# A change to a kernel

A Trainium2 kernel in Tile for eight cores. Each change is traced through the code before it is run; then its result is given, and at the end why.

## The inputs

From the reference program:

~~~python
kernel_name = 'mk_seq_preln_d1_jaxref_r8_46ca5b'
~~~

The reference program's inputs, by name, type and shape, before any split over the cores:

~~~text
L0_attn_x: bfloat16 [8, 512, 128]
L0_attn_Wk: bfloat16 [128, 128]
L0_attn_bk: bfloat16 [128]
L0_attn_Wv: bfloat16 [128, 512]
L0_attn_bv: bfloat16 [512]
L0_attn_Wf: bfloat16 [512, 128]
L0_attn_bf: bfloat16 [128]
L0_ffn_w_q: bfloat16 [128, 512]
L0_ffn_w_k: bfloat16 [128, 512]
L0_ffn_w_gate: bfloat16 [128, 64]
L0_ffn_value_experts: bfloat16 [8, 8, 128, 64]
L0_ffn_output_experts: bfloat16 [8, 8, 64, 128]
~~~

## The kernel

This version passes the check below.

~~~python
from concourse import mybir
F32 = mybir.dt.float32
BF = mybir.dt.bfloat16
HF = mybir.dt.float16
ALU = mybir.AluOpType
ACT = mybir.ActivationFunctionType
AX = mybir.AxisListType
def input_shard_spec():
    return {"L0_attn_x": (("core_a", "core_b", "hbm"), None, None)}
def kernel(tc, ins, outs):
    nc = tc.nc
    out = outs[0]
    x_d = ins["L0_attn_x"]
    NT = 4
    gdram = [nc.dram_tensor(f"gate_rows{t}", [64, 128], BF) for t in range(NT)]
    from contextlib import ExitStack
    with ExitStack() as es:
        cst = es.enter_context(tc.sbuf_pool(name="cst", bufs=1))
        per = es.enter_context(tc.sbuf_pool(name="per", bufs=1))
        gp = es.enter_context(tc.sbuf_pool(name="gp", bufs=2))
        g1p = es.enter_context(tc.sbuf_pool(name="g1p", bufs=1))
        wk = es.enter_context(tc.sbuf_pool(name="wk", bufs=2))
        pp = es.enter_context(tc.sbuf_pool(name="pp", bufs=6))
        ps_sc = es.enter_context(tc.psum_pool(name="ps_sc", bufs=2))
        ps_one = es.enter_context(tc.psum_pool(name="ps_one", bufs=1))
        ps_py = es.enter_context(tc.psum_pool(name="ps_py", bufs=4))
        xb = cst.tile([128, NT, 128], BF, name="xb")
        nc.sync.dma_start(out=xb[:, 0, :], in_=x_d[0, 0:128, :])
        nc.sync.dma_start(out=xb[:, 1:NT, :], in_=x_d[0, 128:512, :].rearrange("(t p) d -> p t d", p=128))
        Wk = cst.tile([128, 128], BF, name="Wk")
        nc.scalar.dma_start(out=Wk[:], in_=ins["L0_attn_Wk"][:, :])
        Wv = cst.tile([128, 512], BF, name="Wv")
        nc.sync.dma_start(out=Wv[:], in_=ins["L0_attn_Wv"][:, :])
        bias = cst.tile([128, 768], BF, name="bias")
        nc.vector.memset(bias[:], 0.0)
        nc.scalar.dma_start(out=bias[0:1, 0:128], in_=ins["L0_attn_bk"][:].unsqueeze(0))
        nc.scalar.dma_start(out=bias[0:1, 128:640], in_=ins["L0_attn_bv"][:].unsqueeze(0))
        nc.scalar.dma_start(out=bias[0:1, 640:768], in_=ins["L0_attn_bf"][:].unsqueeze(0))
        e0 = cst.tile([128, 128], BF, name="e0")
        nc.vector.memset(e0[:], 0.0)
        nc.vector.memset(e0[0:1, :], 1.0)
        Wf = cst.tile([128, 4, 128], BF, name="Wf")
        nc.sync.dma_start(out=Wf[:], in_=ins["L0_attn_Wf"][:, :].rearrange("(c p) d -> p c d", p=128))
        Wf32 = cst.tile([128, 4, 128], F32, name="Wf32")
        Wg = cst.tile([128, 64], BF, name="Wg")
        nc.sync.dma_start(out=Wg[:], in_=ins["L0_ffn_w_gate"][:, :])
        Wq2 = cst.tile([128, 512], BF, name="Wq2")
        nc.sync.dma_start(out=Wq2[:], in_=ins["L0_ffn_w_q"][:, :])
        Wk2 = cst.tile([128, 512], BF, name="Wk2")
        nc.sync.dma_start(out=Wk2[:], in_=ins["L0_ffn_w_k"][:, :])
        VE = cst.tile([128, 8, 8, 64], BF, name="VE")
        for e in range(8):
            nc.sync.dma_start(out=VE[:, :, e, :], in_=ins["L0_ffn_value_experts"][e, :, :, :].rearrange("h d k -> d h k"))
        OE = cst.tile([128, 4, 8, 128], BF, name="OE")
        for h in range(8):
            nc.sync.dma_start(
                out=OE[64 * (h % 2) : 64 * (h % 2) + 64, h // 2, :, :],
                in_=ins["L0_ffn_output_experts"][:, h, :, :].rearrange("e k d -> k e d"),
            )
        ones_f = cst.tile([128, 128], F32, name="ones_f")
        nc.vector.memset(ones_f[:], 1.0)
        id_f = cst.tile([128, 128], F32, name="id_f")
        nc.gpsimd.affine_select(
            out=id_f[:], in_=ones_f[:], pattern=[[-1, 128]], compare_op=ALU.is_equal, fill=0.0, base=0, channel_multiplier=1
        )
        id_h = cst.tile([128, 128], HF, name="id_h")
        nc.vector.tensor_copy(id_h[:], id_f[:])
        id_b = cst.tile([128, 128], BF, name="id_b")
        nc.vector.tensor_copy(id_b[:], id_f[:])
        neg4 = cst.tile([128, 4, 128], BF, name="neg4")
        nc.vector.memset(neg4[:].rearrange("p a q -> p (a q)"), 0.0)
        nc.gpsimd.affine_select(
            out=neg4[:], in_=neg4[:], pattern=[[0, 4], [1, 128]], compare_op=ALU.is_ge, fill=-1e30, base=0, channel_multiplier=-1
        )
        mhalf = cst.tile([128, NT], F32, name="mhalf")
        nc.vector.memset(mhalf[:], -0.5)
        QM = [per.tile([128, 4, 4, 128], HF, name=f"QM{t}") for t in range(NT)]
        qM2 = [per.tile([128, 4, 2, 128], BF, name=f"qM2_{t}") for t in range(NT)]
        nc.vector.memset(QM[0][:].rearrange("p s j q -> p (s j q)").bitcast(F32), 0.0)
        KT = per.tile([128, NT, 4, 128], HF, name='KT')
        Qx = [per.tile([128, 16, 4, 8], HF, name=f"Qx{t}") for t in range(NT)]
        Kx = [per.tile([128, 16, 4, 8], HF, name=f"Kx{t}") for t in range(NT)]
        Vh = [per.tile([128, 16, 33], BF, name=f"Vh{t}") for t in range(NT)]
        Vl = [per.tile([128, 16, 32], BF, name=f"Vl{t}") for t in range(NT)]
        V2 = [per.tile([128, 8, 65], BF, name=f"V2_{t}") for t in range(NT)]
        def zero_pads(t):
            if t > 0:
                nc.gpsimd.memset(QM[t][:].rearrange("p s j q -> p (s j q)").bitcast(F32), 0.0)
            nc.gpsimd.memset(qM2[t][:].rearrange("p c j q -> p (c j q)").bitcast(F32), 0.0)
        def pads(t):
            nc.gpsimd.memset(Qx[t][:, :, 3, :], 0.0)
            nc.gpsimd.memset(Kx[t][:, :, 3, :], 0.0)
            nc.gpsimd.memset(Vh[t][:, :, 32:33], 1.0)
            nc.gpsimd.memset(V2[t][:, :, 64:65], 1.0)
        pads(0)
        kT2 = [per.tile([128, 4, 128], BF, name=f"kT2_{t}") for t in range(NT)]
        x2T_ = [per.tile([128, 2, 128], HF, name=f"x2T{t}") for t in range(NT)]
        gm_ = [per.tile([128, 8, 8], BF, name=f"gm{t}") for t in range(NT)]
        gmB = [None] * NT
        gmX = [[] for _ in range(NT)]
        xx1 = [per.tile([128, 128], F32, name=f"xx1_{t}") for t in range(NT)]
        xn = [per.tile([128, 128], F32, name=f"xn{t}") for t in range(NT)]
        own = [per.tile([128, 128], BF, name=f"own{t}") for t in range(NT)]
        every = [per.tile([128, 8, 128], BF, name=f"every{t}") for t in range(NT)]
        def rstd_of(var, n, tag):
            ve = wk.tile([128, n], F32, name=f"ve_{tag}", tag=f"ve_{tag}")
            nc.vector.tensor_scalar(ve[:], var, 1e-5, None, op0=ALU.add)
            r = wk.tile([128, n], F32, name=f"r_{tag}", tag=f"r_{tag}")
            nc.gpsimd.tensor_tensor(r[:], ve[:], mhalf[:, 0:n], op=ALU.pow)
            return r
        mv1 = per.tile([128, NT, 2], F32, name="mv1")
        def ln1(ts):
            for t in ts:
                st = wk.tile([128, 6], F32, name="st", tag="st")
                nc.vector.bn_stats(st[:], xb[:, t, :])
                nc.vector.bn_aggr(mv1[:, t, :], st[:])
            return rstd_of(mv1[:, ts[0] : ts[-1] + 1, 1], len(ts), f"ln1{ts[0]}")
        def prologue(t, r1):
            x1 = wk.tile([128, 128], F32, name="x1", tag="x1")
            nc.vector.tensor_scalar(x1[:], xb[:, t, :], mv1[:, t, 0:1], r1, op0=ALU.subtract, op1=ALU.mult)
            nc.gpsimd.tensor_tensor(xx1[t][:], x1[:], xb[:, t, :], op=ALU.add)
            qx = Qx[t][:]
            xs = wk.tile([128, 2, 128], HF, name="xs", tag="xs")
            nc.vector.tensor_copy(xs[:, 0, :], x1[:])
            nc.vector.tensor_tensor(xs[:, 1, :], x1[:], xs[:, 0, :], op=ALU.subtract)
            xhv = xs[:, 0, :].rearrange("p (h d) -> p h d", d=8)
            cp = nc.vector.tensor_copy if t == 0 else nc.gpsimd.tensor_copy
            cp(qx[:, :, 0:2, :], xhv.unsqueeze(2).to_broadcast([128, 16, 2, 8]))
            cp(qx[:, :, 2, :], xs[:, 1, :].rearrange("p (h d) -> p h d", d=8))
            yield
            pt = ps_py.tile([128, 2, 128], HF, name="pt", tag="py")
            nc.tensor.transpose(pt[:, 0, :], xs[:, 0, :], id_h[:])
            nc.tensor.transpose(pt[:, 1, :], xs[:, 1, :], id_h[:])
            x1T = wk.tile([128, 2, 128], HF, name="x1T", tag="x1T")
            nc.scalar.copy(x1T[:], pt[:])
            yield
            qs = qx.rearrange("p (s j) a d -> p s (j a d)", s=4)
            pq = ps_py.tile([128, 4, 128], HF, name="pq", tag="py")
            for s in range(4):
                nc.tensor.transpose(pq[:, s, :], qs[:, s, :], id_h[:])
            if t < 2:
                for j in range(4):
                    (nc.scalar.copy if j % 2 else nc.vector.tensor_copy)(QM[t][32 * j : 32 * j + 32, :, j, :], pq[32 * j : 32 * j + 32, :, :])
            else:
                QT = wk.tile([128, 4, 128], HF, name="QT", tag="QT")
                nc.scalar.copy(QT[:], pq[:])
                for j in range(4):
                    nc.sync.dma_start(out=QM[t][32 * j : 32 * j + 32, :, j, :], in_=QT[32 * j : 32 * j + 32, :, :])
            yield
            pk = ps_py.tile([128, 128], F32, name="pk", tag="py")
            nc.tensor.matmul(pk[:], x1T[:, 0, :], Wk[:], start=True, stop=False)
            nc.tensor.matmul(pk[:], x1T[:, 1, :], Wk[:], start=False, stop=False)
            nc.tensor.matmul(pk[:], e0[:], bias[:, 0:128], start=False, stop=True)
            kx = Kx[t][:]
            pkv = pk[:].rearrange("p (h d) -> p h d", d=8)
            nc.vector.tensor_copy(kx[:, :, 0:4:2, :], pkv.unsqueeze(2).to_broadcast([128, 16, 2, 8]))
            nc.vector.tensor_tensor(kx[:, :, 1, :], pkv, kx[:, :, 0, :], op=ALU.subtract)
            yield
            pv = ps_py.tile([128, 512], F32, name="pv", tag="py")
            nc.tensor.matmul(pv[:], x1T[:, 0, :], Wv[:], start=True, stop=False)
            nc.tensor.matmul(pv[:], x1T[:, 1, :], Wv[:], start=False, stop=False)
            nc.tensor.matmul(pv[:], e0[:], bias[:, 128:640], start=False, stop=True)
            pvv = pv[:].rearrange("p (h d) -> p h d", d=32)
            nc.scalar.copy(Vh[t][:, :, 0:32], pvv)
            nc.vector.tensor_tensor(Vl[t][:], pvv, Vh[t][:, :, 0:32], op=ALU.subtract)
            yield
            ks = kx.rearrange("p (s j) a d -> p s (j a d)", s=4)
            pk2 = ps_py.tile([128, 4, 128], HF, name="pk2", tag="py")
            for s in range(4):
                nc.tensor.transpose(pk2[:, s, :], ks[:, s, :], id_h[:])
            nc.vector.tensor_copy(KT[:, t, :, :], pk2[:])
            yield
        cnt = [0]
        def attn1_units(t):
            kbs = [t] + list(range(t))
            out_ = []
            for u in range(2):
                st = {}
                for i, kb in enumerate(kbs):
                    for ss in range(2):
                        out_.append((t, u, st, kb, 2 * u + ss, ss, i == 0 and ss == 0, i == len(kbs) - 1, i == len(kbs) - 1 and ss == 1))
            return out_
        P = {}
        def sc_exp(n, unit):
            t, u, st, kb, s_, ss, first, lastkb, fin = unit
            sc = ps_sc.tile([128, 4, 128], F32, name="sc", tag="sc")
            nc.tensor.matmul(sc[:], KT[:, kb, s_, :], QM[t][:, s_, :, :], start=True, stop=kb != t)
            if kb == t:
                nc.tensor.matmul(sc[:], id_b[:], neg4[:], start=False, stop=True)
            p = pp.tile([128, 4, 128], F32, name="p", tag="p")
            nc.scalar.activation(p[:], sc[:], ACT.Exp)
            hi = p[:].bitcast(BF).rearrange("p h (q two) -> p h q two", two=2)[:, :, :, 1]
            lo = pp.tile([128, 4, 128], BF, name="lo", tag="lo")
            eng = nc.gpsimd if n % 5 in (1, 3) else nc.vector
            eng.tensor_tensor(lo[:], p[:], hi, op=ALU.subtract)
            P[n] = (hi, lo)
        def pv_unit(n, unit):
            t, u, st, kb, s_, ss, first, lastkb, fin = unit
            hi, lo = P.pop(n)
            if first:
                st["acc"] = ps_one.tile([128, 8, 33], F32, name="acc", tag="acc1")
            acc = st["acc"]
            for j in range(4):
                h = 4 * s_ + j
                a = 4 * ss + j
                nc.tensor.matmul(acc[:, a, :], hi[:, j, :], Vh[kb][:, h, :], start=first and j == 0, stop=False, skip_group_check=True)
                nc.tensor.matmul(acc[:, a, 0:32], hi[:, j, :], Vl[kb][:, h, :], start=False, stop=False, skip_group_check=True)
            for j in range(4):
                h = 4 * s_ + j
                a = 4 * ss + j
                nc.tensor.matmul(acc[:, a, :], lo[:, j, :], Vh[kb][:, h, :], start=False, stop=lastkb, skip_group_check=True)
            if fin:
                rs = wk.tile([128, 8], F32, name="rs", tag="rs")
                nc.vector.reciprocal(rs[:], acc[:, :, 32])
                nc.vector.tensor_tensor(
                    o1[:, t, 8 * u : 8 * u + 8, :], acc[:, :, 0:32], rs[:].unsqueeze(2).to_broadcast([128, 8, 32]), op=ALU.mult
                )
        def gelu(o1, n):
            g = g1p.tile([128, n, 4, 128], F32, name="g", tag=f"g{n}")
            nc.scalar.activation(g[:].rearrange("p t c n -> p (t c n)"), o1.rearrange("p t h d -> p (t h d)"), ACT.Gelu)
            return g
        def post1(t, g):
            pg = ps_py.tile([128, 4, 128], F32, name="pg", tag="py")
            for c in range(4):
                nc.tensor.transpose(pg[:, c, :], g[:, c, :], id_f[:])
            gT = wk.tile([128, 4, 128], F32, name="gT", tag="gT")
            nc.scalar.copy(gT[:], pg[:])
            yield
            pw = ps_py.tile([128, 128], F32, name="pw", tag="py")
            nc.tensor.matmul(pw[:], e0[:], bias[:, 640:768], start=True, stop=False)
            for c in range(4):
                nc.tensor.matmul(pw[:], gT[:, c, :], Wf32[:, c, :], start=False, stop=c == 3)
            nc.vector.tensor_tensor(xn[t][:], pw[:], xx1[t][:], op=ALU.add)
            yield
        def gates(t):
            st = wk.tile([128, 6], F32, name="st2", tag="st")
            nc.vector.bn_stats(st[:], xn[t][:])
            mv = wk.tile([128, 2], F32, name="mv2", tag="mv2")
            nc.vector.bn_aggr(mv[:], st[:])
            r = rstd_of(mv[:, 1:2], 1, "ln2")
            x2 = wk.tile([128, 128], F32, name="x2", tag="x2")
            nc.vector.tensor_scalar(x2[:], xn[t][:], mv[:, 0:1], r[:], op0=ALU.subtract, op1=ALU.mult)
            x2s = wk.tile([128, 2, 128], HF, name="x2s", tag="x2s")
            nc.vector.tensor_copy(x2s[:, 0, :], x2[:])
            nc.vector.tensor_tensor(x2s[:, 1, :], x2[:], x2s[:, 0, :], op=ALU.subtract)
            yield
            yield
            pt = ps_py.tile([128, 2, 128], HF, name="pt2", tag="py")
            nc.tensor.transpose(pt[:, 0, :], x2s[:, 0, :], id_h[:])
            nc.tensor.transpose(pt[:, 1, :], x2s[:, 1, :], id_h[:])
            x2T = x2T_[t]
            nc.vector.tensor_copy(x2T[:], pt[:])
            yield
            pl = ps_py.tile([128, 8, 8], F32, name="pl", tag="py")
            plf = pl[:].rearrange("p h e -> p (h e)")
            nc.tensor.matmul(plf, x2T[:, 0, :], Wg[:], start=True, stop=False)
            nc.tensor.matmul(plf, x2T[:, 1, :], Wg[:], start=False, stop=True)
            lmax = wk.tile([128, 8], F32, name="lmax", tag="lmax")
            nc.vector.tensor_reduce(lmax[:], pl[:], axis=AX.X, op=ALU.max)
            oh = wk.tile([128, 8, 8], F32, name="oh", tag="oh")
            nc.vector.tensor_tensor(oh[:], pl[:], lmax[:].unsqueeze(2).to_broadcast([128, 8, 8]), op=ALU.is_equal)
            th = wk.tile([128, 8], F32, name="th", tag="th")
            nc.scalar.activation(th[:], lmax[:], ACT.Tanh, scale=0.5)
            gt = wk.tile([128, 8], F32, name="gt", tag="gt")
            nc.vector.tensor_scalar(gt[:], th[:], 0.5, 0.5, op0=ALU.mult, op1=ALU.add)
            gm = gm_[t]
            nc.vector.tensor_tensor(gm[:], oh[:], gt[:].unsqueeze(2).to_broadcast([128, 8, 8]), op=ALU.mult)
            yield
            yield
            pgm = ps_py.tile([64, 128], BF, name="pgm", tag="py")
            nc.tensor.transpose(pgm[:], gm[:].rearrange("p h e -> p (h e)"), id_b[:])
            gmT = wk.tile([64, 128], BF, name="gmT", tag="gmT")
            nc.vector.tensor_copy(gmT[:], pgm[:])
            nc.sync.dma_start(out=gdram[t][:, :], in_=gmT[:])
            gmB[t] = gp.tile([128, 4, 8, 128], BF, name=f"gmB{t}", tag="gmB")
            for h2 in range(2):
                src = gdram[t][:, :].rearrange("(hp two e) n -> two hp (e n)", two=2, e=8)[h2, :, :]
                nc.sync.dma_start(
                    out=gmB[t][64 * h2 : 64 * h2 + 64, :, :, :].rearrange("p hp e n -> p hp (e n)"), in_=src.partition_broadcast(64)
                )
            yield
        def values(t):
            x2T = x2T_[t]
            for W in (Wq2, Wk2):
                pq = ps_py.tile([128, 4, 128], F32, name="pq2", tag="py")
                for c in range(4):
                    nc.tensor.matmul(pq[:, c, :], W[:, 128 * c : 128 * c + 128], x2T[:, 0, :], start=True, stop=True)
                if W is Wk2:
                    nc.scalar.copy(kT2[t][:], pq[:])
                else:
                    nc.scalar.copy(qM2[t][0:64, :, 0, :], pq[0:64, :, :])
                    nc.vector.tensor_copy(qM2[t][64:128, :, 1, :], pq[64:128, :, :])
                yield
            gmv = lambda h: gm_[t][:, h, :].unsqueeze(1).to_broadcast([128, 64, 8])
            va = None
            G = [None, None]
            for i in range(11):
                if i < 8:
                    h = i
                    if h % 4 == 0:
                        G[h // 4] = wk.tile([128, 4, 64, 8], BF, name="G", tag="G")
                    py = ps_py.tile([128, 64, 8], F32, name="py", tag="py")
                    nc.tensor.matmul(py[:], x2T[:, 0, :], VE[:, h, :, :].rearrange("p e k -> p k e"), start=True, stop=True)
                    Gh = G[h // 4][:, h % 4, :, :]
                    if h in (2, 3, 6):
                        nc.vector.tensor_tensor(Gh, py[:], gmv(h), op=ALU.mult)
                    else:
                        Y = wk.tile([128, 64, 8], BF, name="Y", tag="Y")
                        nc.scalar.copy(Y[:], py[:])
                        (nc.gpsimd if h in (0, 4) else nc.vector).tensor_tensor(Gh, Y[:], gmv(h), op=ALU.mult)
                if i in (6, 10):
                    hg = i // 8
                    if va is None:
                        va = ps_py.tile([128, 8, 64], F32, name="va", tag="py")
                    for e in range(8):
                        nc.tensor.matmul(
                            va[:, 4 * hg : 4 * hg + 4, :], id_b[:], G[hg][:, :, :, e], start=hg == 0 and e == 0, stop=e == 7, skip_group_check=True
                        )
                yield
            nc.scalar.copy(V2[t][:, :, 0:64], va[:])
            yield
        def attn2(t):
            units = [(u, kb) for u in range(2) for kb in range(t + 1)]
            ps = {}
            acc = None
            L = 2
            for n in range(len(units) + L):
                if n < len(units):
                    u, kb = units[n]
                    sc = ps_sc.tile([128, 4, 128], F32, name="sc2", tag="sc")
                    for c_ in range(2):
                        c = 2 * u + c_
                        nc.tensor.matmul(sc[:, 2 * c_ : 2 * c_ + 2, :], kT2[kb][:, c, :], qM2[t][:, c, :, :], start=c_ == 0, stop=True, skip_group_check=True)
                    p = pp.tile([128, 4, 128], BF, name="p2", tag="p2")
                    nc.scalar.activation(p[:], sc[:], ACT.Exp, scale=0.125)
                    if kb == t:
                        nc.gpsimd.affine_select(
                            out=p[:], in_=p[:], pattern=[[0, 4], [1, 128]], compare_op=ALU.is_ge, fill=0.0, base=0, channel_multiplier=-1
                        )
                    ps[n] = p
                if n >= L:
                    u, kb = units[n - L]
                    p = ps.pop(n - L)
                    if kb == 0:
                        acc = ps_one.tile([128, 4, 65], F32, name="acc2", tag="acc2")
                    for c in range(4):
                        nc.tensor.matmul(
                            acc[:, c, :], p[:, c, :], V2[kb][:, 4 * u + c, :], start=kb == 0 and c == 0, stop=kb == t, skip_group_check=True
                        )
                    if kb == t:
                        rs = wk.tile([128, 4], F32, name="rs2", tag="rs2")
                        nc.vector.reciprocal(rs[:], acc[:, :, 64])
                        nc.vector.tensor_tensor(
                            o2[t][:, 4 * u : 4 * u + 4, :], acc[:, :, 0:64], rs[:].unsqueeze(2).to_broadcast([128, 4, 64]), op=ALU.mult
                        )
                yield
        def out2(t):
            pf = ps_py.tile([128, 128], F32, name="pf", tag="py")
            po = ps_py.tile([128, 4, 128], BF, name="po", tag="py")
            for hp in range(4):
                nc.tensor.transpose(po[:, hp, :], o2[t][:, 2 * hp : 2 * hp + 2, :].rearrange("p a k -> p (a k)"), id_b[:])
            yield
            for hp in range(4):
                og = wk.tile([128, 8, 128], BF, name="og", tag="og")
                nc.vector.tensor_tensor(
                    og[:], po[:, hp, :].unsqueeze(1).to_broadcast([128, 8, 128]), gmB[t][:, hp, :, :], op=ALU.mult
                )
                for e in range(8):
                    nc.tensor.matmul(pf[:], og[:, e, :], OE[:, hp, e, :], start=hp == 0 and e == 0, stop=hp == 3 and e == 7)
                yield
            nc.vector.tensor_tensor(own[t][:], pf[:], xn[t][:], op=ALU.add)
            send(t)
            yield
        def send(t):
            with tc.collective(replica_groups=[list(range(8))], shared_outs=[every[t][:]], sems=1) as cc:
                (recv,) = cc.sems
                cc.remote_dma_broadcast_einops(every[t][:], own[t][:], remote_sem=recv, repeat="R p f -> S p R f")
                cc.wait_inc(recv, 16, acquire=[every[t][:]])
            nc.sync.dma_start(out=out[:, 128 * t : 128 * t + 128, :].rearrange("r p d -> p r d"), in_=every[t][:])
        o1 = per.tile([128, NT, 16, 32], F32, name="o1")
        o2 = [per.tile([128, 8, 64], BF, name=f"o2_{t}") for t in range(NT)]
        units = [x for t in range(NT) for x in attn1_units(t)]
        L = 3
        def zip_(*gens):
            gens = list(gens)
            while gens:
                for g in list(gens):
                    try:
                        next(g)
                        yield
                    except StopIteration:
                        gens.remove(g)
        def seq(*gens):
            for g in gens:
                yield from g
        def pre(t):
            pads(t)
            zero_pads(t)
            yield from prologue(t, state["rb"][:, t - 1 : t])
        def pg_(ts):
            g = gelu(o1[:, ts[0] : ts[-1] + 1, :, :], len(ts))
            for _ in range(3):
                yield
            yield from zip_(*[seq(post1(t, g[:, i, :, :]), gates(t)) for i, t in enumerate(ts)])
        state = {}
        def stage2():
            yield from values(0)
            for t in range(NT):
                a = seq(attn2(t), out2(t))
                if t < NT - 1:
                    yield from zip_(a, values(t + 1))
                else:
                    yield from a
        def fills():
            yield 0
            state["W"] = nc.gpsimd.tensor_copy(Wf32[:], Wf[:])
            for _ in pre(2):
                yield 0
            for _ in pre(3):
                yield 0
            yield 15
            for _ in pg_([0, 1]):
                yield 15
            for _ in values(0):
                yield 19
            yield 27
            for _ in pg_([2]):
                yield 27
        with tc.manual_schedule(engines={mybir.EngineType.PE}):
            ra = ln1([0])
            p0 = prologue(0, ra[:, 0:1])
            next(p0)
            state["rb"] = ln1([1, 2, 3])
            for _ in zip_(p0, pre(1)):
                pass
            zero_pads(0)
            f = fills()
            f2 = stage2()
            nxt = next(f)
            for n in range(len(units) + L):
                if n < len(units):
                    sc_exp(n, units[n])
                if nxt is not None and n >= nxt:
                    nxt = next(f, None)
                if n >= L:
                    pv_unit(n - L, units[n - L])
            while nxt is not None:
                nxt = next(f, None)
            for _ in pg_([3]):
                pass
            for t in range(NT):
                for _ in seq(values(t) if t else iter(()), attn2(t), out2(t)):
                    pass
~~~

## The check

Each version is built for the chip and then run in the instruction-level simulator with its race detector on. The run must end, and the outputs must be finite and agree with the reference within bounds. A version can fail by a data race, a semaphore race, a deadlock, NaN or inf, wrong values, a read of memory that it has not written, or a refusal by the build. The simulator fills memory that was never written with NaN and refuses most reads of bytes that still belong to an earlier tile. Tile gives a tile its slot at its first write; tiles of one tag take their slots in the order in which the code first writes them, while other ready work may be reordered; a deadlock over slots is found when the kernel is built. The race detector takes semaphore waits and drains, with what follows from them, as order. Queue order serves between TensorE's matmuls and transposes, except in the row-tile case below; on another engine it does not order a compute instruction's write after an earlier compute instruction's read, whatever the distance. It also counts as data races, when nothing orders them, two engines on one PSUM bank and 32-partition quadrant, reads included; two matmuls from different row tiles of one tiling mode into one bank and quadrant; and two Pool instructions in which different Q7 cores both read or both write the same 16 partitions, the cores being counted from each operand's start partition. A wait on an engine's compute instruction covers its earlier compute instructions. Most reads of SBUF or PSUM bytes last written under another tensor's name are refused, padding included.

## Change 1, to the kernel above

~~~diff
--- before.py
+++ after.py
@@ -23,7 +23,8 @@
         pp = es.enter_context(tc.sbuf_pool(name="pp", bufs=6))
         ps_sc = es.enter_context(tc.psum_pool(name="ps_sc", bufs=2))
         ps_one = es.enter_context(tc.psum_pool(name="ps_one", bufs=1))
-        ps_py = es.enter_context(tc.psum_pool(name="ps_py", bufs=4))
+        ps_py = es.enter_context(tc.psum_pool(name="ps_py", bufs=3))
+        ps_a1 = es.enter_context(tc.psum_pool(name="ps_a1", bufs=2))
         xb = cst.tile([128, NT, 128], BF, name="xb")
         nc.sync.dma_start(out=xb[:, 0, :], in_=x_d[0, 0:128, :])
         nc.sync.dma_start(out=xb[:, 1:NT, :], in_=x_d[0, 128:512, :].rearrange("(t p) d -> p t d", p=128))
@@ -198,7 +199,7 @@
             t, u, st, kb, s_, ss, first, lastkb, fin = unit
             hi, lo = P.pop(n)
             if first:
-                st["acc"] = ps_one.tile([128, 8, 33], F32, name="acc", tag="acc1")
+                st["acc"] = ps_a1.tile([128, 8, 33], F32, name="acc", tag="acc1")
             acc = st["acc"]
             for j in range(4):
                 h = 4 * s_ + j
@@ -404,10 +405,9 @@
             yield from zip_(*[seq(post1(t, g[:, i, :, :]), gates(t)) for i, t in enumerate(ts)])
         state = {}
         def stage2():
-            yield from values(0)
-            for t in range(NT):
+            for t in range(3):
                 a = seq(attn2(t), out2(t))
-                if t < NT - 1:
+                if t < 2:
                     yield from zip_(a, values(t + 1))
                 else:
                     yield from a
@@ -426,6 +426,8 @@
             yield 27
             for _ in pg_([2]):
                 yield 27
+            for _ in zip_(seq(attn2(0), out2(0)), values(1)):
+                yield 27
         with tc.manual_schedule(engines={mybir.EngineType.PE}):
             ra = ln1([0])
             p0 = prologue(0, ra[:, 0:1])
@@ -435,7 +437,6 @@
                 pass
             zero_pads(0)
             f = fills()
-            f2 = stage2()
             nxt = next(f)
             for n in range(len(units) + L):
                 if n < len(units):
@@ -446,8 +447,9 @@
                     pv_unit(n - L, units[n - L])
             while nxt is not None:
                 nxt = next(f, None)
-            for _ in pg_([3]):
+            for _ in zip_(pg_([3]), values(2)):
                 pass
-            for t in range(NT):
-                for _ in seq(values(t) if t else iter(()), attn2(t), out2(t)):
-                    pass
+            for _ in zip_(seq(attn2(1), out2(1)), values(3)):
+                pass
+            for _ in seq(attn2(2), zip_(out2(2), attn2(3)), out2(3)):
+                pass
~~~

### Trace

1. The diff, hunk by hunk.
 - Pools: `ps_py` goes from 4 to 3 slots; a new `ps_a1` has 2.
 - `pv_unit`: the attention-1 accumulator moves to `ps_a1`, still tag `acc1`; `ps_one` keeps only `acc2`.
 - `stage2`: rewritten bounds.
 - `fills`: gains `zip_(seq(attn2(0), out2(0)), values(1))` with `yield 27`.
 - `f2 = stage2()` goes.
 - Tail: `zip_(pg_([3]), values(2))`, then `zip_(seq(attn2(1), out2(1)), values(3))`, then `seq(attn2(2), zip_(out2(2), attn2(3)), out2(3))`.

2. PSUM space. Before: `sc` 2, `acc1` 1, `acc2` 1, `py` 4, which is 8 banks. After: `sc` 2, `acc2` 1, `py` 3, `acc1` 2, again 8. The Trainium skill gives 8 banks of 2 KiB per partition. The largest `py` tile is `pv`, 512 fp32, one bank; `acc` is 8*33*4 = 1056 bytes. It fits.

3. The accumulator with two slots. `st["acc"]` is made once per (t, u) and each group's first matmul carries `start=first and j == 0`. Two groups now sit in two banks, so a `start` that clears a bank's bits cannot touch the other group. Later heads write columns whose bits are clear and overwrite. The group ends in `fin`, which reads all eight heads after both `ss` have run. This closes.

4. `stage2` is a generator function that nothing calls any more. Its old object `f2` was never advanced. No instruction changes.

5. When does the new zip in `fills` run? There are 4+8+12+16 = 40 units and the loop has 43 trips. Trips 0 to 11 run `pre(2)` and `pre(3)`, trip 12 gives 15, trips 15 to 33 run the 19 yields of `pg_([0,1])`, and trips 34 to 42 take nine of the 14 yields of `values(0)`. The rest drains in `while nxt is not None`: the end of `values(0)`, `pg_([2])`, then the new zip. So `kT2[0]`, `V2[0]`, `x2T_[1]`, `gm_[1]` and `gmB[0]` all have writers earlier in the code than `attn2(0)`, `values(1)` and `out2(0)`.

6. Reads in the tail. `values(2)` reads `x2T_[2]` and `gm_[2]`, written in `pg_([2])`. `attn2(1)` reads `V2[0..1]`, written by `values(0)` and `values(1)`. `values(3)` reads `x2T_[3]`, from `pg_([3])` one zip earlier. `attn2(2)` needs `values(2)`; `attn2(3)` needs `values(3)`; both are done. Each `values(t)` runs exactly once, and each `out2(t)` follows its own `attn2(t)`. No read precedes its writer.

7. Three `py` slots where tiles live within one step: `pt`, `pq`, `pk`, `pv`, `pk2`, `pg`, `pw`, `pt2`, `pl`, `pgm`, `pq2`, `py`. Their readers do not need a later PE instruction, so these only wait on one another's evacuation. The tiles held across yields are `po` and `pf` in `out2` and `va` in `values`. Can these three plus one `py` close a cycle, PE being in manual order?

8. First zip: `attn2(0)` has 2 units and 4 yields, so `po` is written in round 5, `pf` first in round 6 (hp 0), and hp 3 comes in round 9. `values(1)` spends rounds 1 and 2 on the two W passes; i=0 is round 3, so i=6, which first writes `va`, is round 9, after hp 3. By then the last `og` has read `po`. Held: `pf` and `va`; one slot serves `py`. The `own` add that frees `pf` needs only finished matmuls. No cycle here.

9. Third zip: `attn2(1)` has 4 units and 6 yields. `po` is round 7, hp 0 with `pf` round 8, hp 1 round 9, hp 2 round 10, hp 3 round 11. `values(3)` again writes `va` in round 9, after `py` of h=6, and `py` of h=7 in round 10. After round 9 the held tiles are `po`, `pf`, `va`: all three slots. `py` of h=7 must wait for a release, and `po` is released only by the `og` of hp 3, later in the code. Is that a deadlock?

10. What the hp 3 `og` needs: `po`, complete; `gmB[1]`, loaded by DMA; and an `og` slot. Tag `og` has 2 slots, so hp 3 takes the slot of hp 1, freed by hp 1's eight matmuls in round 9, ahead of `py` h=7 on PE. Likewise hp 2 takes hp 0's slot, freed in round 8. These are `nc.vector` multiplies, and only PE is in manual schedule, so VectorE may take the hp 3 multiply while PE's next first write waits. That multiply frees `po`, h=7 takes the bank, and hp 3's matmuls follow. The wait ends; it costs time only.

11. In round 9 itself: `py` h=6 needs the third slot, freed by the scalar copy of h=5; `va` then needs h=6's slot, freed by the vector multiply into `G[1]`. `G[1]` comes from the 2-slot `G` tag, whose previous tile was last read in `values(2)`. Closed.

12. Second zip and last line. `pg_([3])` beside `values(2)`: only `va` is held, two slots serve the rest. `zip_(out2(2), attn2(3))`: `po` and `pf` in `py`, while `attn2(3)` uses `sc` and `acc2`, a different pool. `acc2` has one slot, but `attn2(2)` has ended and each u is evacuated by VectorE. `p2` has 6 slots and at most 3 are pending.

13. `gmB` has 2 slots. `gmB[2]` is written in `pg_([2])`, before `out2(0)` in the code, and so waits for `gmB[0]`'s release there. PE needs `gmB[2]` first in `out2(2)`, well after. `gmB[3]` waits for `out2(1)`, and its first PE dependant is `out2(3)`. `gmT` and `gdram[3]` do not depend on that slot. No loop forms.

14. `send(t)` still runs in order 0, 1, 2, 3 with its own `every[t]` and count 16; no increment or wait is altered. `tc.collective` holds no yield, so no zip splits it. Each bank's accesses across engines are ordered through the tile's dependences.

15. Weighing: every reader has its writer, banks sum to 8, and order is kept. The riskiest access is `py` for h=7 in the third zip with `po`, `pf` and `va` holding all slots; the `og` allocation on VectorE with two slots, the needed one freed by hp 1's matmuls, closes it. The forecast is a pass, with slot deadlock as the residual risk.

Verdict before the run: it passes the check (chance of passing: 82 in 100).

### Result

The version passed the check.

## Why change 1 passed

A near version deadlocked:

~~~text
concourse.bass_interp.DeadlockException: Deadlock detected!
Tile acc2_1916 (needed by I-1917, InstMatmult from kernel.py::348) is waiting for a slot of tag 'acc2' (without tag= or offset=, a tile's tag is its name) of pool 'ps_one' (bufs=1); all of that tag's slots are held by acc2_1906.
If the tiles on a line above must be live at the same time, raise bufs= for their tag or give some of them another tag.
Core 0, ins I-1918, InstMatmult from kernel.py::348 deadlocked waiting for instruction I-1917, InstMatmult from kernel.py::348 to start in instruction I-1918
[cut]
~~~

From that version to this one:

~~~diff
--- before.py
+++ after.py
@@ -419,5 +419,5 @@
             for _ in pre(3):
                 yield 0
-            yield 14
+            yield 15
             for _ in pg_([0, 1]):
                 yield 15
@@ -452,4 +452,4 @@
             for _ in zip_(seq(attn2(1), out2(1)), values(3)):
                 pass
-            for _ in zip_(seq(attn2(2), out2(2)), seq(attn2(3), out2(3))):
+            for _ in seq(attn2(2), zip_(out2(2), attn2(3)), out2(3)):
                 pass
~~~

The change opens two overlaps that could lock slots. In the third zip, after round 9, `po`, `pf` and `va` hold all three `py` slots, and `py` of h=7 waits for the last read of `po`, the hp 3 `og` multiply, which stands later in the code. VectorE is not under `tc.manual_schedule`, and that multiply needs `po` and `gmB[1]`, both written earlier in the code, and the `og` slot that hp 1's matmuls free, so the wait ends.

The tighter point is `acc2`: one slot in `ps_one`, while PE keeps code order. The line `seq(attn2(2), zip_(out2(2), attn2(3)), out2(3))` finishes `attn2(2)` before `attn2(3)` starts; only `out2(2)`, which uses `py`, overlaps it.

The near version had `zip_(seq(attn2(2), out2(2)), seq(attn2(3), out2(3)))`. At its third step each `attn2` asks for its first accumulator. The second request comes while the first group still has its kb 1 and kb 2 matmuls later on PE, so its slot cannot be released. That matches "Tile acc2_1916 ... all of that tag's slots are held by acc2_1906"; the message does not name t, but no other line runs two `attn2` together, so these are the tiles of t=2 and t=3. The rule comes from the message and from `bufs=1` with PE order in the code. The other differing line, `yield 14`, touches no `acc2` tile; it is a separate fault, since `gelu` for [0, 1] would then stand in trip 14 before `pv_unit` of unit 11 writes the last heads of `o1` for t=1.

On a chip. No chip run of this version is shown, and a pass in the simulator leaves that open.

The trace in hindsight. The forecast was right. Steps 9 and 10 settle the `py` question and step 12 the `acc2` one: "`acc2` has one slot, but `attn2(2)` has ended". The recount agrees: 8 banks; 40 units and 43 trips; 12 yields of `pre`, 19 of `pg_([0,1])`, 14 of `values(0)`, nine of them inside the loop; in the third zip `po` in round 7, hp 3 in round 11, `va` in round 9. The pass settles, for build and simulator, the doubt left open in step 15, a slot deadlock. Step 10 relies on VectorE being free to take ready work while PE waits, which the manual schedule naming only PE supports."}

To carry over. When generators are interleaved under a manual PE order, check each single-slot tag that both write: the PE instructions that the release of one generator's tile needs must stand before the other's first write in that order. For a tag whose slots all fill, check that the freeing read needs no later PE instruction.
